# A change to a kernel

A Trainium2 kernel in raw Bass. Each change is traced through the code before it is run; then its result is given, and at the end why.

## The inputs

From the reference program:

~~~python
kernel_name = 'mk_seq_preln_d1_jaxref_r8_221f88'
~~~

The reference program's inputs, by name, type and shape:

~~~text
L0_attn_x: float32 [4, 1024, 128]
L0_attn_dn_g: float32 [128]
L0_attn_dn_b: float32 [128]
L0_attn_gates_w: float32 [128, 384]
L0_attn_gates_b: float32 [384]
L0_attn_lr_w: float32 [128, 1]
L0_attn_lr_b: float32 [1]
L0_attn_out_w: float32 [128, 128]
L0_attn_out_b: float32 [128]
L0_attn_mn_g: float32 [128]
L0_attn_mn_b: float32 [128]
L0_attn_w1: float32 [128, 128]
L0_attn_b1: float32 [128]
L0_attn_w2: float32 [128, 128]
L0_attn_b2: float32 [128]
L0_ffn_gate_w: float32 [8, 128]
L0_ffn_expert_w: float32 [8, 128, 128]
~~~

## The kernel

This version passes the check below. Parts that the changes do not touch are left out, as marked.

~~~python
from contextlib import ExitStack
import concourse.bass as bass
from concourse import mybir
P = 128
Q = 32
EPS = 1e-5
ALU = mybir.AluOpType
ACT = mybir.ActivationFunctionType
AX_X = mybir.AxisListType.X
F32 = mybir.dt.float32
I32 = mybir.dt.int32
def delta_block_kernel(
    nc: bass.Bass,
    x: bass.AP, dn_g: bass.AP, dn_b: bass.AP, gates_w: bass.AP, gates_b: bass.AP,
    lr_w: bass.AP, lr_b: bass.AP, out_w: bass.AP, out_b: bass.AP,
    mn_g: bass.AP, mn_b: bass.AP, w1: bass.AP, b1: bass.AP, w2: bass.AP, b2: bass.AP,
    gate_w: bass.AP, expert_w: bass.AP,
    out: bass.AP,
):
    NS, L, C = x.shape
    E, F, _ = expert_w.shape
    T = L // P
    NB = P // Q
    TN = T * NS
    VW = C + 1
    EH = E // 2
# ... lines 27 to 29 left out
    with ExitStack() as ctx:
        def sb(name, shape, dtype=F32):
            return ctx.enter_context(nc.sbuf_tensor(name, shape, dtype))
        def sem(name):
            return ctx.enter_context(nc.semaphore(name))
        ps = ctx.enter_context(nc.psum_tensor("ps", [P, 8, 512], F32))
        def tiles(bank):
            return ps[:, bank, :].rearrange("p (n c) -> p n c", n=NS)
        def rows(t):
            return t.rearrange("p n c -> p (n c)")
        ident = sb("ident", [P, P])
        cent = sb("cent", [P, P])
        epsc = sb("epsc", [P, 1])
        wq, wqT, wk = sb("wq", [P, C]), sb("wqT", [P, C]), sb("wk", [P, C])
# ... lines 44 to 54 left out
        ewT, ewC = sb("ewT", [P, E, F]), sb("ewC", [P, E, F])
        x_all = sb("x_all", [P, T, NS, C])
        h_all = sb("h_all", [P, T, NS, C])
        xnT_all = sb("xnT_all", [P, T, NS, P])
# ... lines 59 to 96 left out
        x_loaded = [sem(f"x_loaded{t}") for t in range(T)]
        k_loaded, v_loaded, g_loaded, w_loaded, e_loaded = (sem("k_loaded"), sem("v_loaded"), sem("g_loaded"),
                                                            sem("w_loaded"), sem("e_loaded"))
        zeroed, ident_ready, cent_ready, xi_ready, consts_ready, cleared = (sem("zeroed"), sem("ident_ready"), sem("cent_ready"),
                                                                   sem("xi_ready"), sem("consts_ready"), sem("cleared"))
        stats_done, mv_done, ab_done, sd_done = sem("stats_done"), sem("mv_done"), sem("ab_done"), sem("sd_done")
        rr_done, nb_done = sem("rr_done"), sem("nb_done")
        xh_pool, xh_act, xT_mm, xnT_ready = sem("xh_pool"), sem("xh_act"), sem("xT_mm"), sem("xnT_ready")
        kT_mm, kT_ready, v_mm, v_ready = sem("kT_mm"), sem("kT_ready"), sem("v_mm"), sem("v_ready")
        k_mm, k_ready, g_mm, g_ready, gd_done, last_gd = (sem("k_mm"), sem("k_ready"), sem("g_mm"), sem("g_ready"),
                                                          sem("gd_done"), sem("last_gd"))
        h_ready, xb2_ready = sem("h_ready"), sem("xb2_ready")
        lt_done, rd_done, nkl_done, xi_set, elim = (sem("lt_done"), sem("rd_done"), sem("nkl_done"), sem("xi_set"),
                                                    sem("elim"))
        dT_done, d_done, nk_done = sem("dT_done"), sem("d_done"), sem("nk_done")
        wT_mm, wT_ready, ewT_mm, ewT_ready, ewI_ready = (sem("wT_mm"), sem("wT_ready"), sem("ewT_mm"), sem("ewT_ready"),
                                                         sem("ewI_ready"))
        ewC_mm, ewC_ready, bqB_ready = sem("ewC_mm"), sem("ewC_ready"), sem("bqB_ready")
        tt_set, tt_first, da_set = sem("tt_set"), sem("tt_first"), sem("da_set")
        ya_mm, yb_mm, ya_ready, yb_ready = sem("ya_mm"), sem("yb_mm"), sem("ya_ready"), sem("yb_ready")
        za_mm, zb_mm, za_ready, zb_ready = sem("za_mm"), sem("zb_mm"), sem("za_ready"), sem("zb_ready")
        y64_mm, y64_ready, t12_mm, t12_ready = sem("y64_mm"), sem("y64_ready"), sem("t12_mm"), sem("t12_ready")
        ks_mm, rv_ready, w_mm, w_ready, lrw_ready = (sem("ks_mm"), sem("rv_ready"), sem("w_mm"), sem("w_ready"),
                                                     sem("lrw_ready"))
        s_mm, s_ready, m_mm = sem("s_mm"), sem("s_ready"), sem("m_mm")
        mT_ready, mw_mm, mw_ready, cb_mm, cb_ready, gn_mm, gn_ready = (
            sem("mT_ready"), sem("mw_mm"), sem("mw_ready"), sem("cb_mm"), sem("cb_ready"), sem("gn_mm"), sem("gn_ready"))
        dl_mm, hcb_ready, h2_ready, xb_ready = sem("dl_mm"), sem("hcb_ready"), sem("h2_ready"), sem("xb_ready")
        hst_done, hmv_done, hsd_done, hrr_done, hnb_done = (sem("hst_done"), sem("hmv_done"), sem("hsd_done"),
                                                            sem("hrr_done"), sem("hnb_done"))
        tn_ready, tT_mm, tT_ready = sem("tn_ready"), sem("tT_mm"), sem("tT_ready")
        hid_mm, hid_ready, out_mm, x1_ready = sem("hid_mm"), sem("hid_ready"), sem("out_mm"), sem("x1_ready")
        x1T_mm, x1T_ready, gate_mm, max_done, mask_ready = (sem("x1T_mm"), sem("x1T_ready"), sem("gate_mm"),
                                                            sem("max_done"), sem("mask_ready"))
        xst_done, xmv_done, xsd_done, xrr_done = sem("xst_done"), sem("xmv_done"), sem("xsd_done"), sem("xrr_done")
        ex_mm, picked, default_set, scaled, added, stored = (sem("ex_mm"), sem("picked"), sem("default_set"), sem("scaled"), sem("added"),
                                                  sem("stored"))
        last_added = sem("last_added")
        block = ctx.enter_context(nc.Block())
        def earlier(eng, semaphore, value):
            if value > 0:
                eng.wait_ge(semaphore, value)
        def diagonal(t):
            return t[:, :, :].rearrange("p a b -> p (a b)")[:, 0:Q * Q:Q + 1]
        @block.sync
        def _(sp):
            for t in range(2):
                sp.dma_start(x_all[:, t], x_v[:, t]).then_inc(x_loaded[t], 16)
            for dst, src in ((wvl[:, 0:C], gates_w[:, 2 * C:3 * C]), (wvl[:, C:VW], lr_w),
                             (bv[:, :], gates_b[2 * C:3 * C].partition_broadcast(P)),
                             (lrb[:, :], lr_b.partition_broadcast(P))):
                sp.dma_start(dst, src).then_inc(v_loaded, 16)
            for t in range(2, T):
                sp.dma_start(x_all[:, t], x_v[:, t]).then_inc(x_loaded[t], 16)
            for dst, src in ((b2s[:, :], b2.partition_broadcast(P)), (wq[:, :], gates_w[:, 0:C]), (wo[:, :], out_w),
                             (w1s[:, :], w1), (w2s[:, :], w2), (bo[:, :], out_b.partition_broadcast(P)),
                             (mng, mn_g.unsqueeze(1)), (mnb, mn_b.unsqueeze(1)), (b1c, b1.unsqueeze(1)),
                             (bqc, gates_b[0:C].unsqueeze(1))):
                sp.dma_start(dst, src).then_inc(w_loaded, 16)
            sp.dma_start(gw[:, :], gate_w).then_inc(e_loaded, 16)
            sp.dma_start(ew[:, :, :], expert_w.rearrange("e f h -> f e h")).then_inc(e_loaded, 16)
            for t in range(T - 1):
                sp.wait_ge(added, t + 1)
                sp.dma_start(out_v[:, t], x_all[:, t]).then_inc(stored, 16)
            for half in range(2):
                sp.wait_ge(last_added, half + 1)
                n = slice(2 * half, 2 * half + 2)
                sp.dma_start(out_v[:, T - 1, n], x_all[:, T - 1, n]).then_inc(stored, 16)
            sp.wait_ge(stored, 16 * (T + 1))
        @block.gpsimd
        def _(pool):
            nc.gpsimd.memset(ident[:], 0.0).then_inc(zeroed, 1)
            pool.wait_ge(zeroed, 1)
            nc.gpsimd.affine_select(out=ident[:], in_=ident[:], compare_op=ALU.not_equal, fill=1.0, base=0,
                                    pattern=[[-1, P]], channel_multiplier=1).then_inc(ident_ready, 1)
            nc.gpsimd.memset(epsc[:], EPS).then_inc(consts_ready, 1)
            nc.gpsimd.memset(xi[:], 0.0).then_inc(xi_ready, 1)
            nc.gpsimd.memset(cent[:], 1.0 / C).then_inc(zeroed, 1)
            def xh_(t):
                s = t % 2
                pool.wait_ge(rr_done, t + 1)
                earlier(pool, xT_mm, t - 1)
                for n in range(2):
                    nc.gpsimd.tensor_scalar(xh[s][:, n], x_all[:, t, n], mv[:, 0, t, n, 0:1], rr[:, t, 1, n:n + 1],
                                            ALU.subtract, ALU.mult).then_inc(xh_pool, 1)
            def blocks(t):
                pool.wait_ge(g_ready, t + 1)
                pool.wait_ge(xh_pool, 2 * min(t + 3, T))
                pool.wait_ge(cleared, t + 1)
                for b in range(NB):
                    r = slice(Q * b, Q * b + Q)
                    earlier(pool, gd_done, NB * t + b)
                    nc.gpsimd.tensor_copy(gd_all[r, :, t * NS:t * NS + NS].rearrange("p c n -> p n c"),
                                          gg_all[r, t, :, Q * b:Q * b + Q]).then_inc(gd_done, 1)
            def clear(t):
                earlier(pool, gd_done, NB * t)
                nc.gpsimd.memset(tt_all[:, t], 0.0).then_inc(cleared, 1)
            xh_(0)
            xh_(1)
            for t in range(T):
                clear(t)
                if t + 2 < T:
                    xh_(t + 2)
                if t < T - 1:
                    blocks(t)
            for s in range(2):
                nc.gpsimd.memset(da[s][:], 0.0).then_inc(cleared, 1)
            pool.wait_ge(zeroed, 2)
            pool.wait_ge(ident_ready, 1)
            nc.gpsimd.tensor_tensor(cent[:], ident[:], cent[:], ALU.subtract).then_inc(cent_ready, 1)
            pool.wait_ge(ewT_ready, 1)
            nc.gpsimd.tensor_tensor(ewT[:], ewT[:], ident[:, :].unsqueeze(1).broadcast_to([P, E, F]),
                                    ALU.add).then_inc(ewI_ready, 1)
            pool.wait_ge(w_loaded, 16 * 10)
            for t in range(T):
                pool.wait_ge(h_ready, t + 1)
                nc.gpsimd.tensor_tensor(x_all[:, t], x_all[:, t], b2s[:, :].unsqueeze(1).broadcast_to([P, NS, C]),
                                        ALU.add).then_inc(xb2_ready, 1)
            def tt_(t, of):
                for j, b in enumerate(of):
                    r = slice(Q * b, Q * b + Q)
                    if j == 0 and t > 1:
                        pool.wait_ge(da_set, (NB - 1) * t)
                    earlier(pool, tt_set, j if t == 0 else 2 + NB * (t - 1) + j)
                    nc.gpsimd.tensor_copy(tt_all[r, t, :, Q * b:Q * b + Q],
                                          dT_all[r, :, t * NS:t * NS + NS].rearrange("p r n -> p n r")).then_inc(tt_set, 1)
            def da_(t):
                earlier(pool, t12_mm, t - 1)
                pool.wait_ge(tt_set, 2 + NB * t)
                for b in range(NB - 1):
                    r = slice(Q * b, Q * b + Q)
                    pool.wait_ge(da_set, (NB - 1) * t + b)
                    nc.gpsimd.tensor_copy(da[t % 2][r, :, Q * (b % 2):Q * (b % 2) + Q],
                                          d_all[r, :, t * NS:t * NS + NS].rearrange("p r n -> p n r")).then_inc(da_set, 1)
            pool.wait_ge(cleared, T + 2)
            pool.wait_ge(xb2_ready, T)
            pool.wait_ge(dT_done, 1)
            tt_(0, (1, 3))
            tt_(1, range(NB))
            pool.wait_ge(d_done, 1)
            for t in range(1, T):
                da_(t)
                if t + 1 < T:
                    tt_(t + 1, range(NB))
            pool.wait_ge(cb_ready, 1)
            pool.wait_ge(da_set, (NB - 1) * T)
            def hcb_(t):
                nc.gpsimd.tensor_tensor(h_all[:, t], h_all[:, t], cb[:], ALU.add).then_inc(hcb_ready, 1)
            def xb_(t):
                pool.wait_ge(h2_ready, t + 1)
                nc.gpsimd.tensor_tensor(x_all[:, t], x_all[:, t], h_all[:, t], ALU.add).then_inc(xb_ready, 1)
            def add_(t):
                pool.wait_ge(scaled, t + 1)
                nc.gpsimd.tensor_tensor(x_all[:, t], x_all[:, t], sel[t % 2], ALU.add).then_inc(added, 1)
            hcb_(0)
            hcb_(1)
            xb_(0)
            xb_(1)
            for t in range(T):
                if t + 2 < T:
                    hcb_(t + 2)
                if t > 0:
                    add_(t - 1)
                if t + 2 < T:
                    xb_(t + 2)
        @block.scalar
        def _(act):
            for dst, src in ((dng, dn_g.unsqueeze(1)), (dnb, dn_b.unsqueeze(1))):
                act.dma_start(dst, src).then_inc(g_loaded, 16)
            for dst, src in ((wk[:, :], gates_w[:, C:2 * C]), (bkc, gates_b[C:2 * C].unsqueeze(1))):
                act.dma_start(dst, src).then_inc(k_loaded, 16)
            def root(t):
                act.wait_ge(ab_done, t + 1)
                nc.scalar.activation(sd[:, t], ab[:, t], ACT.Sqrt).then_inc(sd_done, 1)
            def xh_(t):
                act.wait_ge(nb_done, t + 1)
                earlier(act, xT_mm, t - 1)
                for n in range(2, NS):
                    last = nc.scalar.activation(xh[t % 2][:, n], x_all[:, t, n], ACT.Identity, bias=nb[:, t, 1, n:n + 1],
                                                scale=rr[:, t, 1, n:n + 1])
                last.then_inc(xh_act, 1)
            def xnT_(t):
                act.wait_ge(xT_mm, t + 1)
                nc.scalar.activation(rows(xnT_all[:, t]), ps[:, 0, :], ACT.Identity, bias=dnb, scale=dng).then_inc(xnT_ready, 1)
            def kT_(t):
                act.wait_ge(kT_mm, t + 1)
                nc.scalar.activation(rows(kT_all[:, t]), ps[:, 1, :], ACT.Identity, bias=bkc).then_inc(kT_ready, 1)
            def k_(t):
                act.wait_ge(k_mm, t + 1)
                nc.scalar.copy(rows(k_all[:, t]), ps[:, 4, :]).then_inc(k_ready, 1)
            def gg_(t):
                act.wait_ge(g_mm, t + 1)
                if t == T - 1:
                    for b in range(2):
                        r = slice(Q * b, Q * b + Q)
                        nc.scalar.copy(gd_all[r, :, t * NS:t * NS + NS].rearrange("p c n -> p n c"),
                                       tiles(5 + t % 2)[r, :, Q * b:Q * b + Q]).then_inc(last_gd, 1)
                    act.wait_ge(last_gd, NB)
                nc.scalar.copy(rows(gg_all[:, t]), ps[:, 5 + t % 2, :]).then_inc(g_ready, 1)
            def h_(t):
                for n in range(NS):
                    last = nc.scalar.activation(h_all[:, t, n], x_all[:, t, n], ACT.Identity, bias=nb[:, t, 0, n:n + 1],
                                                scale=rr[:, t, 0, n:n + 1])
                last.then_inc(h_ready, 1)
# ... lines 301 to 318 left out
            nc.scalar.activation(nkl[:], diagonal(lt), ACT.Sqrt).then_inc(nkl_done, 1)
            act.wait_ge(wT_mm, 1)
            nc.scalar.copy(wqT[:], ps[:, 0, 0:C])
            nc.scalar.copy(gwT[:], ps[:, 0, C:C + E]).then_inc(wT_ready, 1)
            for q in range(2):
                act.wait_ge(ewT_mm, q + 1)
                last = nc.scalar.copy(ewT[:, EH * q:EH * q + EH, :].rearrange("p e f -> p (e f)"), ps[:, 1 + q, :])
            last.then_inc(ewT_ready, 1)
            h_(0)
            h_(1)
            act.wait_ge(ewC_mm, 3)
            nc.scalar.copy(gwC[:], ps[:, 0, 0:E])
            for q in range(2):
# ... lines 332 to 335 left out
            def ya(t):
                act.wait_ge(ya_mm, t + 1)
                nc.scalar.copy(yT[t % 2][0:Q].rearrange("p n c -> p (n c)"), ps[0:Q, 5, 0:NS * Q]).then_inc(ya_ready, 1)
            def za(t):
                act.wait_ge(za_mm, t + 1)
                nc.scalar.mul(tt_all[0:Q, t, :, Q:2 * Q], ps[0:Q, 5, NS * Q:2 * NS * Q].rearrange("p (n c) -> p n c", n=NS), -1.0)
                nc.scalar.mul(da[t % 2][Q:2 * Q, :, 0:Q],
                              ps[Q:2 * Q, 5, 2 * NS * Q:3 * NS * Q].rearrange("p (n c) -> p n c", n=NS), -1.0).then_inc(za_ready, 1)
            def y64_(t):
                act.wait_ge(y64_mm, t + 1)
                nc.scalar.copy(rows(y64[t % 2][:, :, :]), ps[0:2 * Q, 7, 0:2 * NS * Q]).then_inc(y64_ready, 1)
            def w_(t, n):
                act.wait_ge(w_mm, t * NS + n + 1)
                nc.scalar.copy(ww[:, n, 0:C], ps[:, n, C:2 * C]).then_inc(w_ready, 1)
            def lrw(t, n):
                act.wait_ge(w_ready, t * NS + n + 1)
                at = t * NS + n
                nc.scalar.mul(ww[:, n, C:2 * C], ww[:, n, 0:C], lr_all[:, at:at + 1]).then_inc(lrw_ready, 1)
# ... lines 354 to 377 left out
            act.wait_ge(m_mm, 1)
            nc.scalar.copy(rows(mT[:, :, :]), ps[:, 4, :]).then_inc(mT_ready, 1)
            act.wait_ge(mw_mm, 1)
            nc.scalar.copy(rows(mw[:, :, :]), ps[:, 5, :]).then_inc(mw_ready, 1)
            act.wait_ge(gn_mm, 1)
            nc.scalar.copy(rows(gn[:, :, :]), ps[:, 7, :]).then_inc(gn_ready, 1)
            def hroot(t):
                act.wait_ge(hmv_done, NS * (t + 1))
                nc.scalar.activation(sd2[:, 0, t], mv[:, 1, t, :, 1], ACT.Sqrt, bias=epsc[:, 0:1]).then_inc(hsd_done, 1)
            def xroot(t):
                act.wait_ge(xmv_done, t + 1)
                nc.scalar.activation(sd2[:, 1, t], mv[:, 2, t, :, 1], ACT.Sqrt, bias=epsc[:, 0:1]).then_inc(xsd_done, 1)
            def tn_(t, of):
                act.wait_ge(hnb_done, t + 1)
                earlier(act, tT_mm, t - 1)
                for n in of:
                    nc.scalar.activation(tn[t % 2][:, n], h_all[:, t, n], ACT.Identity, bias=nb2[:, t, n:n + 1],
                                         scale=rr2[:, 0, t, n:n + 1]).then_inc(tn_ready, 1)
            def tT_(t):
                act.wait_ge(tT_mm, t + 1)
                earlier(act, hid_mm, t - 1)
                nc.scalar.activation(rows(tT[t % 2]), ps[:, 1, :], ACT.Identity, bias=mnb, scale=mng).then_inc(tT_ready, 1)
            def hid_(t):
                act.wait_ge(hid_mm, t + 1)
                earlier(act, out_mm, t - 1)
                nc.scalar.activation(rows(hid[t % 2]), ps[:, 2, :], ACT.Relu, bias=b1c).then_inc(hid_ready, 1)
            def x1T_(t):
                act.wait_ge(x1T_mm, t + 1)
                nc.scalar.copy(rows(x1T[t % 2]), ps[:, 1, :]).then_inc(x1T_ready, 1)
            def default(t, pair):
                act.wait_ge(ex_mm, 4 * t + 2 * pair + 1)
                earlier(act, added, t - 1)
                nc.scalar.copy(sel[t % 2][:, 2 * pair:2 * pair + 2], ps[:, 4:6, 0:F]).then_inc(default_set, 1)
            def scale(t):
                act.wait_ge(picked, 2 * (E - 1) * (t + 1))
                act.wait_ge(xrr_done, t + 1)
                for n in range(NS):
                    last = nc.scalar.mul(sel[t % 2][:, n], sel[t % 2][:, n], rr2[:, 1, t, n:n + 1])
                last.then_inc(scaled, 1)
            hroot(0)
            tn_(0, range(NS))
            tT_(0)
            hroot(1)
            hid_(0)
            tn_(1, range(NS))
            x1T_(0)
            for t in range(T):
                if t + 1 < T:
                    tT_(t + 1)
                default(t, 0)
                if t > 0:
                    scale(t - 1)
                if t + 1 < T:
                    hid_(t + 1)
                xroot(t)
                default(t, 1)
                if t + 1 < T:
                    x1T_(t + 1)
                if t + 2 < T:
                    hroot(t + 2)
                    tn_(t + 2, range(NS))
        @block.vector
        def _(dve):
            def moments(which, t, src, of_stats, of_mv):
                for n in range(NS):
                    last = nc.vector.bn_stats(st[:, which, t, n], src[:, t, n])
                last.then_inc(of_stats, 1)
                dve.wait_ge(of_stats, t + 1)
                for n in range(NS):
                    last = nc.vector.bn_aggr(mv[:, which, t, n], st[:, which, t, n])
                last.then_inc(of_mv, 1)
            def stats(t):
                dve.wait_ge(x_loaded[t], 16)
                moments(0, t, x_all, stats_done, mv_done)
                dve.wait_ge(mv_done, t + 1)
                nc.vector.tensor_scalar(ab[:, t, 0], mv[:, 0, t, :, 1], EPS, None, ALU.add)
                nc.vector.tensor_scalar(ab[:, t, 1], mv[:, 0, t, :, 1], 1.0 + EPS, EPS * EPS, ALU.mult, ALU.add).then_inc(ab_done, 1)
            def scale(t):
                dve.wait_ge(sd_done, t + 1)
                nc.vector.reciprocal(rr[:, t], sd[:, t]).then_inc(rr_done, 1)
                dve.wait_ge(rr_done, t + 1)
                nc.vector.scalar_tensor_tensor(nb[:, t], mv[:, 0, t, :, 0].unsqueeze(1).broadcast_to([P, 2, NS]), -1.0, rr[:, t],
                                               ALU.mult, ALU.mult).then_inc(nb_done, 1)
            def v_(t):
                dve.wait_ge(v_mm, t + 1)
                pv = ps[:, 2:4, 0:2 * VW].rearrange("p b (n c) -> p b n c", n=2)
                nc.vector.tensor_tensor(v_all[:, t].rearrange("p (b n) c -> p b n c", b=2), pv[:, :, :, 0:C],
                                        bv[:, :].unsqueeze(1).unsqueeze(1).broadcast_to([P, 2, 2, C]), ALU.add)
                nc.vector.tensor_scalar(lr_all[:, t * NS:t * NS + NS].rearrange("p (b n) -> p b n", b=2), pv[:, :, :, C],
                                        lrb[:, 0:1], None, ALU.add).then_inc(v_ready, 1)
            stats(0)
            scale(0)
# ... lines 470 to 479 left out
            for b in (2, 3):
                r = slice(Q * b, Q * b + Q)
                nc.vector.tensor_copy(gd_all[r, :, (T - 1) * NS:T * NS].rearrange("p c n -> p n c"),
                                      tiles(5 + (T - 1) % 2)[r, :, Q * b:Q * b + Q]).then_inc(last_gd, 1)
            dve.wait_ge(gd_done, NB * (T - 1))
            dve.wait_ge(last_gd, NB)
            nc.vector.transpose(lt[:].rearrange("p c r -> p (c r)"), gd_all[:].rearrange("p c t -> p (c t)")).then_inc(lt_done, 1)
            dve.wait_ge(lt_done, 1)
            dve.wait_ge(xi_ready, 1)
            nc.vector.reciprocal(rd[:], diagonal(lt)).then_inc(rd_done, 1)
            dve.wait_ge(rd_done, 1)
            nc.vector.tensor_tensor(lts[:], lt[:], rd[:].unsqueeze(1).broadcast_to([P, Q, Q]), ALU.mult).then_inc(elim, 1)
            nc.vector.tensor_copy(diagonal(xi), rd[:]).then_inc(elim, 1)
            done, sub_at = 2, [2, 2]
            for j in range(Q - 1):
                m, w = Q - 1 - j, j + 1
                top = m if m * w < 2 * Q else (m + 1) // 2
                halves = [(half, lo, hi) for half, lo, hi in ((0, j + 1, j + 1 + top), (1, j + 1 + top, Q)) if hi > lo]
                mul_at, mul = [0, 0], {}
                for half, lo, hi in halves:
                    mul[half] = prod[:, half * (Q * Q // 2):half * (Q * Q // 2) + (hi - lo) * w].rearrange("p (i k) -> p i k", k=w)
                    dve.wait_ge(elim, sub_at[half])
                    nc.vector.tensor_tensor(mul[half], lts[:, j, lo:hi].unsqueeze(2).broadcast_to([P, hi - lo, w]),
                                            xi[:, j, 0:w].unsqueeze(1).broadcast_to([P, hi - lo, w]),
                                            ALU.mult).then_inc(elim, 1)
                    done += 1
                    mul_at[half] = done
                for half, lo, hi in halves:
                    dve.wait_ge(elim, mul_at[half])
                    nc.vector.tensor_tensor(xi[:, lo:hi, 0:w], xi[:, lo:hi, 0:w], mul[half], ALU.subtract).then_inc(elim, 1)
                    done += 1
                    sub_at[half] = done
                sub_at[1] = max(sub_at)
            dve.wait_ge(elim, done)
            nc.vector.transpose(dT_all[:].rearrange("p r t -> p (r t)"), xi[:].rearrange("p r c -> p (r c)")).then_inc(dT_done, 1)
            nc.vector.transpose(d_all[:], xi[:].rearrange("p r c -> p c r")).then_inc(d_done, 1)
# ... lines 516 to 519 left out
            for b in range(NB - 1):
                r = slice(Q * b, Q * b + Q)
                nc.vector.tensor_copy(da[0][r, :, Q * (b % 2):Q * (b % 2) + Q],
                                      d_all[r, :, 0:NS].rearrange("p r n -> p n r")).then_inc(da_set, 1)
            def yb(t):
                dve.wait_ge(yb_mm, t + 1)
                nc.vector.tensor_copy(yT[t % 2][2 * Q:3 * Q].rearrange("p n c -> p (n c)"),
                                      ps[2 * Q:3 * Q, 6, 0:NS * Q]).then_inc(yb_ready, 1)
            def zb(t):
                dve.wait_ge(zb_mm, t + 1)
                nc.vector.tensor_scalar(tt_all[2 * Q:3 * Q, t, :, 3 * Q:4 * Q],
                                        ps[2 * Q:3 * Q, 6, NS * Q:2 * NS * Q].rearrange("p (n c) -> p n c", n=NS), -1.0, None,
                                        ALU.mult).then_inc(zb_ready, 1)
            def t12(t):
                dve.wait_ge(t12_mm, t + 1)
                nc.vector.tensor_scalar(tt_all[0:2 * Q, t, :, 2 * Q:4 * Q],
                                        ps[0:2 * Q, 7, 2 * NS * Q:4 * NS * Q].rearrange("p (n c) -> p n c", n=NS), -1.0, None,
                                        ALU.mult).then_inc(t12_ready, 1)
            def rv_(t, n):
                at = t * NS + n
                if t == 0:
                    nc.vector.tensor_scalar(rv[:, n], v_all[:, t, n], nk_all[:, at:at + 1], None, ALU.mult).then_inc(rv_ready, 1)
                else:
                    dve.wait_ge(ks_mm, at - NS + 1)
                    nc.vector.scalar_tensor_tensor(rv[:, n], v_all[:, t, n], nk_all[:, at:at + 1], ps[:, n, 0:C],
                                                   ALU.mult, ALU.subtract).then_inc(rv_ready, 1)
            def s_(t, n):
                dve.wait_ge(s_mm, t * NS + n + 1)
                if t == 0:
                    nc.vector.tensor_copy(sm[:, n], ps[:, n, 2 * C:3 * C]).then_inc(s_ready, 1)
                else:
                    nc.vector.tensor_tensor(sm[:, n], ps[:, n, 2 * C:3 * C], sm[:, n], ALU.add).then_inc(s_ready, 1)
            dve.wait_ge(nk_done, 1)
            for n in range(NS):
# ... lines 554 to 557 left out
            for t in range(T):
# ... lines 559 to 561 left out
                if t + 1 < T:
# ... lines 563 to 566 left out
                    t12(t + 1)
            nc.vector.tensor_copy(bqB[:], bqc.broadcast_to([P, P])).then_inc(bqB_ready, 1)
            dve.wait_ge(cb_mm, 1)
            nc.vector.tensor_tensor(cb[:], tiles(6), bo[:, :].unsqueeze(1).broadcast_to([P, NS, C]), ALU.add).then_inc(cb_ready, 1)
            def h2_(t):
                dve.wait_ge(dl_mm, t + 1)
                dve.wait_ge(hcb_ready, t + 1)
                nc.vector.tensor_tensor(h_all[:, t], tiles(0), h_all[:, t], ALU.add).then_inc(h2_ready, 1)
            def hstats(t, of=range(NS)):
                dve.wait_ge(h2_ready, t + 1)
                for n in of:
                    last = nc.vector.bn_stats(st[:, 1, t, n], h_all[:, t, n])
                last.then_inc(hst_done, len(of))
            def haggr(t, of=range(NS)):
                dve.wait_ge(hst_done, NS * (t + 1))
                for n in of:
                    last = nc.vector.bn_aggr(mv[:, 1, t, n], st[:, 1, t, n])
                last.then_inc(hmv_done, len(of))
            def hscale(t):
                dve.wait_ge(hsd_done, t + 1)
                nc.vector.reciprocal(rr2[:, 0, t], sd2[:, 0, t]).then_inc(hrr_done, 1)
            def hbias(t):
                dve.wait_ge(hrr_done, t + 1)
                nc.vector.scalar_tensor_tensor(nb2[:, t], mv[:, 1, t, :, 0], -1.0, rr2[:, 0, t], ALU.mult,
                                               ALU.mult).then_inc(hnb_done, 1)
            def x1_(t):
                dve.wait_ge(out_mm, t + 1)
                dve.wait_ge(xb_ready, t + 1)
                nc.vector.tensor_tensor(x_all[:, t], tiles(2), x_all[:, t], ALU.add).then_inc(x1_ready, 1)
            def xstats(t, of):
                dve.wait_ge(x1_ready, t + 1)
                for n in of:
                    last = nc.vector.bn_stats(st[:, 2, t, n], x_all[:, t, n])
                last.then_inc(xst_done, len(of))
            def xaggr(t):
                dve.wait_ge(xst_done, NS * (t + 1))
                for n in range(NS):
                    last = nc.vector.bn_aggr(mv[:, 2, t, n], st[:, 2, t, n])
                last.then_inc(xmv_done, 1)
            def xscale(t):
                dve.wait_ge(xsd_done, t + 1)
                nc.vector.reciprocal(rr2[:, 1, t], sd2[:, 1, t]).then_inc(xrr_done, 1)
            def choose(t):
                scores = ps[:, 3, 0:NS * E].rearrange("p (n e) -> p n e", n=NS)
                dve.wait_ge(gate_mm, t + 1)
                nc.vector.tensor_reduce(mx[t % 2][:], scores, AX_X, ALU.max).then_inc(max_done, 1)
                dve.wait_ge(max_done, t + 1)
                nc.vector.tensor_tensor(mask[t % 2][:], scores, mx[t % 2][:].unsqueeze(2).broadcast_to([P, NS, E]),
                                        ALU.is_equal).then_inc(mask_ready, 1)
            def pick(t, pair, j):
                e = j + 1
                half = e // EH
                b = 4 + 2 * half
                n = slice(2 * pair, 2 * pair + 2)
                if j == 0:
                    dve.wait_ge(mask_ready, t + 1)
                    dve.wait_ge(default_set, 2 * t + pair + 1)
                else:
                    dve.wait_ge(picked, (E - 1) * (2 * t + pair) + j)
                if j == 0 or e == EH:
                    dve.wait_ge(ex_mm, 4 * t + 2 * pair + half + 1)
                nc.vector.copy_predicated(
                    sel[t % 2][:, n], mask[t % 2][:, n, E - 1 - e].unsqueeze(2).broadcast_to([P, 2, F]),
                    ps[:, b:b + 2, (e % EH) * F:(e % EH) * F + F]).then_inc(picked, 1)
            for t in range(2):
                h2_(t)
                hstats(t)
                haggr(t)
                hscale(t)
                hbias(t)
            x1_(0)
            for t in range(T):
                nxt, far = t + 1 < T, t + 2 < T
                choose(t)
                pick(t, 0, 0)
                xstats(t, (0, 1))
                pick(t, 0, 1)
                xstats(t, (2, 3))
                pick(t, 0, 2)
                if far:
                    h2_(t + 2)
                pick(t, 0, 3)
                xaggr(t)
                pick(t, 0, 4)
                if far:
                    hstats(t + 2, (0, 1))
                pick(t, 0, 5)
                if far:
                    hstats(t + 2, (2, 3))
                pick(t, 0, 6)
                if nxt:
                    x1_(t + 1)
                pick(t, 1, 0)
                if far:
                    haggr(t + 2, (0, 1))
                pick(t, 1, 1)
                if far:
                    haggr(t + 2, (2, 3))
                pick(t, 1, 2)
                xscale(t)
                pick(t, 1, 3)
                if far:
                    hscale(t + 2)
                pick(t, 1, 4)
                if far:
                    hbias(t + 2)
                pick(t, 1, 5)
                pick(t, 1, 6)
            t = T - 1
            dve.wait_ge(xrr_done, T)
            for n in range(NS):
                dve.wait_ge(picked, (E - 1) * (2 * t + n // 2 + 1))
                last = nc.vector.scalar_tensor_tensor(x_all[:, t, n], sel[t % 2][:, n], rr2[:, 1, t, n:n + 1], x_all[:, t, n],
                                                      ALU.mult, ALU.add)
                if n % 2 == 1:
                    last.then_inc(last_added, 1)
        @block.tensor
        def _(pe):
            def turn(bank, src, ready):
                for n in range(NS):
                    last = nc.tensor.transpose(tiles(bank)[:, n], src(n), ident[:])
                last.then_inc(ready, 1)
            def four(bank, lhsT, rhs, ready):
                for n in range(NS):
                    last = nc.tensor.matmul(tiles(bank)[:, n], lhsT(n), rhs(n), start=True, stop=True)
                last.then_inc(ready, 1)
            def xT_(t):
                pe.wait_ge(xh_pool, 2 * t + 2)
                pe.wait_ge(xh_act, t + 1)
                earlier(pe, xnT_ready, t)
                turn(0, lambda n: xh[t % 2][:, n], xT_mm)
            def kT_(t):
                pe.wait_ge(xnT_ready, t + 1)
                earlier(pe, kT_ready, t)
                nc.tensor.matmul(ps[:, 1, :], wk[:], rows(xnT_all[:, t]), start=True, stop=True).then_inc(kT_mm, 1)
            def v_(t):
                earlier(pe, v_ready, t)
                for n in range(NS):
                    last = nc.tensor.matmul(ps[:, 2 + n // 2, VW * (n % 2):VW * (n % 2) + VW], xnT_all[:, t, n], wvl[:],
                                            start=True, stop=True)
                last.then_inc(v_mm, 1)
            def k_(t):
                pe.wait_ge(kT_ready, t + 1)
                earlier(pe, k_ready, t)
                turn(4, lambda n: kT_all[:, t, n], k_mm)
            def gram(t):
                earlier(pe, g_ready, t - 1)
                four(5 + t % 2, lambda n: kT_all[:, t, n], lambda n: kT_all[:, t, n], g_mm)
# ... lines 715 to 718 left out
            for t in range(T):
# ... lines 720 to 723 left out
                k_(t)
                gram(t)
            pe.wait_ge(w_loaded, 16 * 10)
            pe.wait_ge(e_loaded, 32)
            pe.wait_ge(v_ready, T)
            nc.tensor.transpose(ps[:, 0, 0:C], wq[:], ident[:])
            nc.tensor.transpose(ps[:, 0, C:C + E], gw[:], ident[0:E, 0:E]).then_inc(wT_mm, 1)
            for q in range(2):
                turn(1 + q, lambda n: ew[:, E - 1 - (EH * q + n)], ewT_mm)
            pe.wait_ge(k_ready, T)
            pe.wait_ge(cent_ready, 1)
            pe.wait_ge(wT_ready, 1)
            pe.wait_ge(ewI_ready, 1)
            nc.tensor.matmul(ps[:, 0, 0:E], cent[:], gwT[:], start=True, stop=True).then_inc(ewC_mm, 1)
            for q in range(2):
                nc.tensor.matmul(ps[:, 3 + q, :], cent[:], ewT[:, EH * q:EH * q + EH, :].rearrange("p e f -> p (e f)"),
                                 start=True, stop=True).then_inc(ewC_mm, 1)
            pe.wait_ge(ewC_ready, 1)
            pe.wait_ge(g_ready, T)
            def ya(t):
                pe.wait_ge(tt_set, 2 + NB * t)
                pe.wait_ge(tt_first, 1)
                earlier(pe, za_ready, t)
                earlier(pe, zb_ready, t)
                for bank, lo, ready in ((5, 0, ya_mm), (6, 2 * Q, yb_mm)):
                    hi = lo + Q
                    for n in range(NS):
                        last = nc.tensor.matmul(ps[lo:lo + Q, bank, n * Q:n * Q + Q], gg_all[hi:hi + Q, t, n, lo:lo + Q],
                                                tt_all[hi:hi + Q, t, n, hi:hi + Q], start=True, stop=True)
                    last.then_inc(ready, 1)
            def za(t):
                s = t % 2
                pe.wait_ge(da_set, (NB - 1) * (t + 1))
                pe.wait_ge(ya_ready, t + 1)
                for n in range(NS):
                    nc.tensor.matmul(ps[0:Q, 5, (NS + n) * Q:(NS + n + 1) * Q], da[s][0:Q, n, 0:Q], yT[s][0:Q, n],
                                     start=True, stop=True)
                for n in range(NS):
                    last = nc.tensor.matmul(ps[Q:2 * Q, 5, (2 * NS + n) * Q:(2 * NS + n + 1) * Q], yT[s][0:Q, n],
# ... lines 763 to 769 left out
            def y64_(t):
                pe.wait_ge(zb_ready, t + 1)
                earlier(pe, t12_ready, t)
                for n in range(NS):
                    last = nc.tensor.matmul(ps[0:2 * Q, 7, 2 * n * Q:2 * (n + 1) * Q], gg_all[2 * Q:4 * Q, t, n, 0:2 * Q],
                                            tt_all[2 * Q:4 * Q, t, n, 2 * Q:4 * Q], start=True, stop=True)
                last.then_inc(y64_mm, 1)
            def t12(t):
                pe.wait_ge(y64_ready, t + 1)
                pe.wait_ge(za_ready, t + 1)
                for n in range(NS):
                    last = nc.tensor.matmul(ps[0:2 * Q, 7, 2 * (NS + n) * Q:2 * (NS + n + 1) * Q], da[t % 2][0:2 * Q, n, :],
                                            y64[t % 2][:, n], start=True, stop=True)
                last.then_inc(t12_mm, 1)
            def ks(t, n):
                pe.wait_ge(s_ready, (t - 1) * NS + n + 1)
                nc.tensor.matmul(ps[:, n, 0:C], kT_all[:, t, n], sm[:, n], start=True, stop=True).then_inc(ks_mm, 1)
            def w_(t, n):
                pe.wait_ge(rv_ready, t * NS + n + 1)
                if n == 0:
                    pe.wait_ge(t12_ready, t + 1)
                nc.tensor.matmul(ps[:, n, C:2 * C], tt_all[:, t, n], rv[:, n], start=True, stop=True).then_inc(w_mm, 1)
            def s_(t, n):
                pe.wait_ge(w_ready, t * NS + n + 1)
                nc.tensor.matmul(ps[:, n, 2 * C:3 * C], k_all[:, t, n], ww[:, n, 0:C], start=True, stop=True).then_inc(s_mm, 1)
            def m_(t, n):
                pe.wait_ge(lrw_ready, t * NS + n + 1)
                last = nc.tensor.matmul(tiles(4)[:, n], ww[:, n, C:2 * C], k_all[:, t, n], start=t == 0 and n == 0,
                                        stop=t == T - 1, skip_group_check=True)
                if t == T - 1 and n == NS - 1:
                    last.then_inc(m_mm, 1)
# ... lines 801 to 824 left out
            pe.wait_ge(bqB_ready, 1)
            nc.tensor.matmul(ps[:, 6, :], bqB[:], rows(mw[:, :, :]), start=True, stop=True).then_inc(cb_mm, 1)
            nc.tensor.matmul(ps[:, 7, :], wqT[:], rows(mw[:, :, :]), start=True, stop=True).then_inc(gn_mm, 1)
            def delta(t):
                earlier(pe, h2_ready, t)
                four(0, lambda n: xnT_all[:, t, n], lambda n: gn[:, n], dl_mm)
            def tT_(t):
                pe.wait_ge(tn_ready, NS * (t + 1))
                earlier(pe, x1T_ready, t)
                turn(1, lambda n: tn[t % 2][:, n], tT_mm)
            def hid_(t):
                pe.wait_ge(tT_ready, t + 1)
                earlier(pe, x1_ready, t)
                nc.tensor.matmul(ps[:, 2, :], w1s[:], rows(tT[t % 2]), start=True, stop=True).then_inc(hid_mm, 1)
            def out_(t):
                pe.wait_ge(hid_ready, t + 1)
                four(2, lambda n: hid[t % 2][:, n], lambda n: w2s[:], out_mm)
            def x1T_(t):
                pe.wait_ge(x1_ready, t + 1)
                pe.wait_ge(tT_ready, t + 1)
                turn(1, lambda n: x_all[:, t, n], x1T_mm)
            def gate(t):
                pe.wait_ge(x1T_ready, t + 1)
                earlier(pe, mask_ready, t)
                for n in range(NS):
                    last = nc.tensor.matmul(ps[:, 3, n * E:n * E + E], x1T[t % 2][:, n], gwC[:], start=True, stop=True)
                last.then_inc(gate_mm, 1)
            def experts(t, pair, half):
                i = 2 * t + pair
                earlier(pe, picked, (E - 1) * i - (EH if half == 0 else 0))
                for n in range(2):
                    last = nc.tensor.matmul(ps[:, 4 + 2 * half + n, :], x1T[t % 2][:, 2 * pair + n],
                                            ewC[:, EH * half:EH * half + EH, :].rearrange("p e f -> p (e f)"),
                                            start=True, stop=True)
                last.then_inc(ex_mm, 1)
            pe.wait_ge(gn_ready, 1)
            pe.wait_ge(cb_ready, 1)
            delta(0)
            delta(1)
            tT_(0)
            hid_(0)
            out_(0)
            x1T_(0)
            gate(0)
            for t in range(T):
                if t + 1 < T:
                    tT_(t + 1)
                experts(t, 0, 0)
                if t + 1 < T:
                    hid_(t + 1)
                if t + 2 < T:
                    delta(t + 2)
                experts(t, 0, 1)
                if t + 1 < T:
                    out_(t + 1)
                experts(t, 1, 0)
                if t + 1 < T:
                    x1T_(t + 1)
                experts(t, 1, 1)
                if t + 1 < T:
                    gate(t + 1)
_INS = ["x", "dn_g", "dn_b", "gates_w", "gates_b", "lr_w", "lr_b", "out_w", "out_b", "mn_g", "mn_b", "w1", "b1", "w2", "b2"]
def kernel(**inputs):
    import numpy as _np
# ... lines 889 to 893 left out
    for name in [f"L0_attn_{n}" for n in _INS] + ["L0_ffn_gate_w", "L0_ffn_expert_w"]:
        a = _np.ascontiguousarray(inputs[name])
        arrays[f"in_{name}_dram"] = a
        args.append(nc.dram_tensor(f"in_{name}_dram", a.shape, _mybir.dt.from_np(a.dtype), kind="ExternalInput").ap())
    shape = inputs["L0_attn_x"].shape
    args.append(nc.dram_tensor("out_dram", shape, _mybir.dt.float32, kind="ExternalOutput").ap())
# ... lines 900 to 903 left out
~~~

## The check

Each version is built for the chip and then run in the instruction-level simulator with its race detector on. The run must end, and the outputs must be finite and agree with the reference within bounds. A version can fail by a data race, a semaphore race, a deadlock, NaN or inf, wrong values, a read of memory that it has not written, or a refusal by the build. The simulator fills memory that was never written with NaN and refuses most reads of bytes that still belong to an earlier tile.

## Change 1, to the kernel above

~~~diff
--- before.py
+++ after.py
@@ -4,6 +4,7 @@
 P = 128
 Q = 32
 EPS = 1e-5
+FILL = ((14, 9),)
 ALU = mybir.AluOpType
 ACT = mybir.ActivationFunctionType
 AX_X = mybir.AxisListType.X
@@ -109,8 +110,7 @@
         lt_done, rd_done, nkl_done, xi_set, elim = (sem("lt_done"), sem("rd_done"), sem("nkl_done"), sem("xi_set"),
                                                     sem("elim"))
         dT_done, d_done, nk_done = sem("dT_done"), sem("d_done"), sem("nk_done")
-        wT_mm, wT_ready, ewT_mm, ewT_ready, ewI_ready = (sem("wT_mm"), sem("wT_ready"), sem("ewT_mm"), sem("ewT_ready"),
-                                                         sem("ewI_ready"))
+        wT_mm, wT_ready, ewT_mm, ewT_ready = (sem("wT_mm"), sem("wT_ready"), sem("ewT_mm"), sem("ewT_ready"))
         ewC_mm, ewC_ready, bqB_ready = sem("ewC_mm"), sem("ewC_ready"), sem("bqB_ready")
         tt_set, tt_first, da_set = sem("tt_set"), sem("tt_first"), sem("da_set")
         ya_mm, yb_mm, ya_ready, yb_ready = sem("ya_mm"), sem("yb_mm"), sem("ya_ready"), sem("yb_ready")
@@ -132,6 +132,11 @@
         ex_mm, picked, default_set, scaled, added, stored = (sem("ex_mm"), sem("picked"), sem("default_set"), sem("scaled"), sem("added"),
                                                   sem("stored"))
         last_added = sem("last_added")
+        def parts(j):
+            m, w = Q - 1 - j, j + 1
+            top = m if m * w < 2 * Q else (m + 1) // 2
+            return [(half, lo, hi) for half, lo, hi in ((0, j + 1, j + 1 + top), (1, j + 1 + top, Q)) if hi > lo]
+        elim_at = [2 + sum(2 * len(parts(i)) for i in range(j + 1)) for j in range(Q - 1)]
         block = ctx.enter_context(nc.Block())
         def earlier(eng, semaphore, value):
             if value > 0:
@@ -204,11 +209,7 @@
             pool.wait_ge(zeroed, 2)
             pool.wait_ge(ident_ready, 1)
             nc.gpsimd.tensor_tensor(cent[:], ident[:], cent[:], ALU.subtract).then_inc(cent_ready, 1)
-            pool.wait_ge(ewT_ready, 1)
-            nc.gpsimd.tensor_tensor(ewT[:], ewT[:], ident[:, :].unsqueeze(1).broadcast_to([P, E, F]),
-                                    ALU.add).then_inc(ewI_ready, 1)
-            pool.wait_ge(w_loaded, 16 * 10)
-            for t in range(T):
+            def xb2_(t):
                 pool.wait_ge(h_ready, t + 1)
                 nc.gpsimd.tensor_tensor(x_all[:, t], x_all[:, t], b2s[:, :].unsqueeze(1).broadcast_to([P, NS, C]),
                                         ALU.add).then_inc(xb2_ready, 1)
@@ -229,7 +230,8 @@
                     nc.gpsimd.tensor_copy(da[t % 2][r, :, Q * (b % 2):Q * (b % 2) + Q],
                                           d_all[r, :, t * NS:t * NS + NS].rearrange("p r n -> p n r")).then_inc(da_set, 1)
             pool.wait_ge(cleared, T + 2)
-            pool.wait_ge(xb2_ready, T)
+            pool.wait_ge(cent_ready, 1)
+            pool.wait_ge(w_loaded, 16 * 10)
             pool.wait_ge(dT_done, 1)
             tt_(0, (1, 3))
             tt_(1, range(NB))
@@ -238,8 +240,13 @@
                 da_(t)
                 if t + 1 < T:
                     tt_(t + 1, range(NB))
+                pool.wait_ge(tt_set, 2 + NB * min(t + 1, T - 1))
+                pool.wait_ge(da_set, (NB - 1) * (t + 1))
+                xb2_(t)
+                pool.wait_ge(xb2_ready, t)
+            xb2_(0)
             pool.wait_ge(cb_ready, 1)
-            pool.wait_ge(da_set, (NB - 1) * T)
+            pool.wait_ge(xb2_ready, T)
             def hcb_(t):
                 nc.gpsimd.tensor_tensor(h_all[:, t], h_all[:, t], cb[:], ALU.add).then_inc(hcb_ready, 1)
             def xb_(t):
@@ -251,14 +258,15 @@
             hcb_(0)
             hcb_(1)
             xb_(0)
+            hcb_(2)
             xb_(1)
             for t in range(T):
+                if t + 3 < T:
+                    hcb_(t + 3)
                 if t + 2 < T:
-                    hcb_(t + 2)
+                    xb_(t + 2)
                 if t > 0:
                     add_(t - 1)
-                if t + 2 < T:
-                    xb_(t + 2)
         @block.scalar
         def _(act):
             for dst, src in ((dng, dn_g.unsqueeze(1)), (dnb, dn_b.unsqueeze(1))):
@@ -421,21 +429,25 @@
             hid_(0)
             tn_(1, range(NS))
             x1T_(0)
+            hroot(2)
             for t in range(T):
                 if t + 1 < T:
                     tT_(t + 1)
+                if t + 2 < T:
+                    tn_(t + 2, (0, 1))
                 default(t, 0)
+                if t + 1 < T:
+                    hid_(t + 1)
+                if t + 2 < T:
+                    tn_(t + 2, (2, 3))
                 if t > 0:
                     scale(t - 1)
-                if t + 1 < T:
-                    hid_(t + 1)
                 xroot(t)
                 default(t, 1)
                 if t + 1 < T:
                     x1T_(t + 1)
-                if t + 2 < T:
-                    hroot(t + 2)
-                    tn_(t + 2, range(NS))
+                if t + 3 < T:
+                    hroot(t + 3)
         @block.vector
         def _(dve):
             def moments(which, t, src, of_stats, of_mv):
@@ -492,9 +504,7 @@
             nc.vector.tensor_copy(diagonal(xi), rd[:]).then_inc(elim, 1)
             done, sub_at = 2, [2, 2]
             for j in range(Q - 1):
-                m, w = Q - 1 - j, j + 1
-                top = m if m * w < 2 * Q else (m + 1) // 2
-                halves = [(half, lo, hi) for half, lo, hi in ((0, j + 1, j + 1 + top), (1, j + 1 + top, Q)) if hi > lo]
+                w, halves = j + 1, parts(j)
                 mul_at, mul = [0, 0], {}
                 for half, lo, hi in halves:
                     mul[half] = prod[:, half * (Q * Q // 2):half * (Q * Q // 2) + (hi - lo) * w].rearrange("p (i k) -> p i k", k=w)
@@ -635,41 +645,46 @@
                 hscale(t)
                 hbias(t)
             x1_(0)
-            for t in range(T):
-                nxt, far = t + 1 < T, t + 2 < T
+            h2_(2)
+            hstats(2)
+            haggr(2)
+            for t in range(T):
+                nxt, ahead, far = t + 1 < T, t + 2 < T, t + 3 < T
                 choose(t)
+                if ahead:
+                    hscale(t + 2)
                 pick(t, 0, 0)
+                if ahead:
+                    hbias(t + 2)
                 xstats(t, (0, 1))
                 pick(t, 0, 1)
                 xstats(t, (2, 3))
                 pick(t, 0, 2)
                 if far:
-                    h2_(t + 2)
+                    h2_(t + 3)
                 pick(t, 0, 3)
                 xaggr(t)
                 pick(t, 0, 4)
                 if far:
-                    hstats(t + 2, (0, 1))
+                    hstats(t + 3, (0, 1))
                 pick(t, 0, 5)
-                if far:
-                    hstats(t + 2, (2, 3))
-                pick(t, 0, 6)
                 if nxt:
                     x1_(t + 1)
+                pick(t, 0, 6)
+                if far:
+                    hstats(t + 3, (2,))
                 pick(t, 1, 0)
                 if far:
-                    haggr(t + 2, (0, 1))
+                    hstats(t + 3, (3,))
                 pick(t, 1, 1)
                 if far:
-                    haggr(t + 2, (2, 3))
+                    haggr(t + 3, (0, 1))
                 pick(t, 1, 2)
                 xscale(t)
                 pick(t, 1, 3)
                 if far:
-                    hscale(t + 2)
+                    haggr(t + 3, (2, 3))
                 pick(t, 1, 4)
-                if far:
-                    hbias(t + 2)
                 pick(t, 1, 5)
                 pick(t, 1, 6)
             t = T - 1
@@ -733,13 +748,19 @@
             pe.wait_ge(k_ready, T)
             pe.wait_ge(cent_ready, 1)
             pe.wait_ge(wT_ready, 1)
-            pe.wait_ge(ewI_ready, 1)
+            pe.wait_ge(ewT_ready, 1)
             nc.tensor.matmul(ps[:, 0, 0:E], cent[:], gwT[:], start=True, stop=True).then_inc(ewC_mm, 1)
             for q in range(2):
                 nc.tensor.matmul(ps[:, 3 + q, :], cent[:], ewT[:, EH * q:EH * q + EH, :].rearrange("p e f -> p (e f)"),
-                                 start=True, stop=True).then_inc(ewC_mm, 1)
+                                 start=True, stop=False)
+                nc.tensor.matmul(ps[:, 3 + q, :], cent[:], ident[:, :].unsqueeze(1).broadcast_to([P, EH, F]),
+                                 start=False, stop=True).then_inc(ewC_mm, 1)
             pe.wait_ge(ewC_ready, 1)
             pe.wait_ge(g_ready, T)
+            for j, count in FILL:
+                pe.wait_ge(elim, elim_at[j])
+                for _ in range(count):
+                    nc.tensor.matmul(ps[:, 0, :], wk[:], rows(xnT_all[:, 0]), start=True, stop=True)
             def ya(t):
                 pe.wait_ge(tt_set, 2 + NB * t)
                 pe.wait_ge(tt_first, 1)
@@ -863,6 +884,7 @@
             delta(1)
             tT_(0)
             hid_(0)
+            delta(2)
             out_(0)
             x1T_(0)
             gate(0)
@@ -872,8 +894,8 @@
                 experts(t, 0, 0)
                 if t + 1 < T:
                     hid_(t + 1)
-                if t + 2 < T:
-                    delta(t + 2)
+                if t + 3 < T:
+                    delta(t + 3)
                 experts(t, 0, 1)
                 if t + 1 < T:
                     out_(t + 1)
~~~

### Trace

1. Hunks in order.
 - `FILL = ((14, 9),)` is a new constant.
 - `ewI_ready` is dropped. `parts(j)` and `elim_at` are new host-side helpers.
 - GpSimd: the in-place `ewT += ident` and its `ewT_ready` wait go. The `b2s` adds become `xb2_(t)`, placed inside the `da_`/`tt_` loop.
 - GpSimd tail: `hcb_(2)` moves early, then `hcb_(t + 3)`, `xb_(t + 2)`, `add_(t - 1)`.
 - ScalarE tail: `hroot(2)` goes before the loop, `tn_(t + 2, ...)` is split around `default(t, 0)`, and `hid_` and `scale` swap.
 - VectorE elimination uses `parts(j)`. The VectorE tail runs `h2_/hstats/haggr` one tile further ahead, and moves `hscale` and `hbias`.
 - TensorE: two accumulating matmuls into banks 3 and 4, filler matmuls into bank 0, and `delta` one tile further ahead.

2. Sizes. `NB` = 4. The vector transposes exchange `Q` and `T * NS` inside 32-wide blocks, and `tiles` splits 512 columns into `NS` pieces of `C`. This fits `NS` = 4, `T` = 8, with `EH` = 4 and `E` = 8 to fill one bank of 512.

3. Is `elim_at` the value VectorE reaches? VectorE starts at `done` = 2 and adds one for each multiply and one for each subtract, so 2 per entry of `parts(j)`. `elim_at[14]` sums the entries for j = 0..14 and adds 2, which is `done` after trip 14. For j = 0, m·w = 31 < 64 gives one part and `elim_at[0]` = 4, matching two increments. The wait can be met, and all increments come from one engine.

4. May the filler write bank 0 then? The last reader is ScalarE's `nc.scalar.copy(gwC[:], ps[:, 0, 0:E])`. TensorE waits `ewC_ready` before the filler; its increment is in left-out lines, though ScalarE's queue is strict FIFO and the `gwC` copy comes before those lines. The operands `wk` and `xnT_all[:, 0]` were read by `kT_` long before. The next bank-0 user is `w_(0, 0)` on TensorE itself with `start=True`, and matmuls complete in program order per the Trainium skill's TensorE page. Nothing is wrong in the printed lines.

5. Does the split product keep `ewC`? Formerly it was `cent.T @ (ewT + ident)`. Now `start=True, stop=False` on `ewT` is followed by `start=False` on `ident` repeated `EH` times, into the same bank with nothing between. The PSUM page says the second adds where bits are set, and the first set all of them. `ewC_mm` still reaches 1 + 2 = 3. `ident` is final, since `cent_ready` follows `ident_ready`. The moving operand has 4×128 = 512 columns with a zero step; the Trainium skill does not say that such a pattern is refused. TensorE now waits `ewT_ready` directly, and GpSimd no longer touches `ewT`.

6. `xb2_` counts. At t = 1: after `tt_(0)` (2) , `tt_(1)` (4) and `tt_(2)` (4), `tt_set` = 10 = 2 + 4·2, and `da_set` = 3 + 3 = 6 = 3·2. `xb2_(1)` makes `xb2_ready` 1, and the wait asks for 1. At t = 4 the waits are 22, 15 and then 4. At t = 7: `tt_set` asks 2 + 28 = 30, `da_set` 24, `xb2_ready` 7, then `xb2_(0)` gives 8. Each is reached. The wait for `w_loaded` at 160 still precedes the first read of `b2s`. Each `xb2_(t)` still waits `h_ready` t + 1. The old code waited for all eight `h_ready` before `tt_(0)`, so ScalarE's `h_` calls cannot need the GpSimd `tt_` work.

7. Prelude of the tail. TensorE: `delta(0)`, `delta(1)`, `tT_(0)`, `hid_(0)`, `delta(2)`. `delta(2)` waits `h2_ready` 2, given by `h2_(1)`, which precedes `hscale(1)` on VectorE. GpSimd issues `hcb_(2)` after `xb_(0)`, needing `h2_ready` 1. VectorE then runs `x1_(0)`, `h2_(2)`, `hstats(2)`, `haggr(2)`, making `hmv_done` 12, and ScalarE's `hroot(2)` waits exactly 12. The prelude gets through.

8. ScalarE, trip t = 0: `tT_(1)`, then `tn_(2, (0, 1))`, then `default(0, 0)`. `tn_` begins with `act.wait_ge(hnb_done, t + 1)`, here 3. `hnb_done` is raised only by `hbias`. `hbias(0)` and `hbias(1)` in the prelude give 2, so the third must come from `hbias(2)`.

9. VectorE, trip t = 0: `choose(0)`, `hscale(2)`, `pick(0, 0, 0)`, and only then `hbias(2)`. `pick` with j = 0 does `dve.wait_ge(default_set, 2 * t + pair + 1)`, here 1. Who raises `default_set`? Only `default(t, pair)` on ScalarE, and the first call is `default(0, 0)`.

10. Can anything break that loop? ScalarE stands at `hnb_done >= 3` with `default(0, 0)` behind it. VectorE stands at `default_set >= 1` with `hbias(2)` behind it. Each engine has one in-order stream, and no other engine increments either semaphore. `hscale(2)` does run, since `hsd_done` reaches 3 from `hroot(2)`, but it only raises `hrr_done`. The cycle is therefore closed: `tn_(2)` needs `hbias(2)`, which needs `pick(0,0,0)`, which needs `default(0,0)`, which is behind `tn_(2)`.

11. Does the run surely get there? Before it ScalarE needs `x1T_(0)` and `tT_(1)`. `tn_(1)` has `hnb_done` 2, TensorE's `tT_(1)` has `tn_ready` 8 and `x1T_ready` 1, so `tT_mm` reaches 2 and `hid_mm` needs only be above zero. TensorE goes on through `experts(0, 0, 0)`, so `ex_mm` is not what holds things. The stop comes in the first trip, on every schedule.

12. Remaining places. GpSimd in trip t orders `hcb_(t+3)`, `xb_(t+2)`, `add_(t-1)`. At t = 0, `xb_(2)` needs `h2_ready` 3, already raised in the VectorE prelude. At t = 5, `xb_(7)` needs `h2_(7)`, issued by VectorE at trip 4. `delta(t + 3)` waits for `h2_ready` t + 3, which guards bank 0 against the VectorE read. No race shows before the stop.

13. Weighing. The accumulation, filler and `xb2_` changes hold on the printed lines. The circular wait between `tn_(2, (0, 1))` and `pick(0, 0, 0)` is certain and comes before any output is stored. The forecast is that the run stops with engines waiting on each other.

Verdict before the run: it deadlocks (chance of passing: 3 in 100).

### Result

The version deadlocked.

~~~text
DeadlockException: Deadlock detected!
simulate(): machine quiescent with 41 timeline(s) still parked — deadlock:
  core 0 I-1672: parked on SemWait { wait: SyncWait { sync_type: semaphore, id: 213, ant_name: Some("default_set"), wait_mode: sem_ge_imm, wait_value: Some(1), wait_reg: None }, receive_overhead_ns: 11 }
  core 0 I-3071: parked on SemWait { wait: SyncWait { sync_type: semaphore, id: 199, ant_name: Some("hid_ready"), wait_mode: sem_ge_imm, wait_value: Some(2), wait_reg: None }, receive_overhead_ns: 29 }
  core 0 I-407: parked on SemWait { wait: SyncWait { sync_type: semaphore, id: 188, ant_name: Some("h2_ready"), wait_mode: sem_ge_imm, wait_value: Some(4), wait_reg: None }, receive_overhead_ns: 35 }
[cut]
~~~

## Trying a fix

Steps 8 to 10 found it: I-1672, `default_set` at 1, is VectorE's `pick(0, 0, 0)`. `hid_ready` at 2 is TensorE's `out_(1)` and `h2_ready` at 4 GpSimd's `xb_(3)`, both downstream. The repair must put `hbias(t + 2)` before that pick, keeping the early `tn_`.

~~~diff
--- before.py
+++ after.py
@@ -654,7 +654,7 @@
                 if ahead:
                     hscale(t + 2)
-                pick(t, 0, 0)
                 if ahead:
                     hbias(t + 2)
+                pick(t, 0, 0)
                 xstats(t, (0, 1))
                 pick(t, 0, 1)
~~~

`hbias(t + 2)` then needs only `hrr_done` from `hscale(t + 2)`, whose `hroot(t + 2)` ScalarE issued before trip t. So `tn_` and `default(t, 0)` can go on, and `hid_(t + 1)` follows. No count changes: `hst_done` still gains 4 per tile and `hmv_done` 4. The remaining risk is a race that the stop hid in the longer lead of `delta`; for the filler, the accumulating pair and this lead, the printed waits cover each. Chance of passing: 88 in 100.

The patched version passed the check.

The run confirms that the stop is gone and that nothing it hid fails the check; the patched version was not run on a chip. The swap cures the fault, adds no wait, and keeps the split `tn_` and the longer lead. It gives up only `pick(t, 0, 0)` between `hscale` and `hbias`. "the printed waits cover each" is too strong: the filler's bank rests on `ewC_ready`, whose increment is in left-out lines.

## Why change 1 failed

The deciding rule comes from the code and two pages of the Trainium skill, "Trainium Architecture — The Big Picture" and "PSUM — Partial Sum Buffer": each engine has its own instruction stream, and the ScalarE and VectorE queues are strict FIFO. Before the change, `tn_(t + 2, range(NS))` stood after both calls of `default` in its trip, so every pick that came before `hbias(t + 2)` could finish. A chip would hang too (not run), as the hang guide lists unsatisfiable waits among causes.

The trace in hindsight. The forecast was right, and by the true cause; steps 8 to 10 decided it.

One side remark is false. Step 11 says "`hid_mm` needs only be above zero". For `tT_(1)` the call is `earlier(act, hid_mm, t - 1)` with value 0, and `earlier` issues no wait at 0, so nothing is needed.

Step 4 rests partly on the left-out lines that raise `ewC_ready` and on the main loop of TensorE, which is only partly printed. The patched version keeps the filler, the accumulating pair and the `xb2_` order, and its pass settles in the simulator the doubts left in steps 4 to 6. No run tested those hunks alone.

To carry over. When work is moved on an in-order engine, check for each wait concerned that its increment is not issued behind a wait that needs, directly or through other engines, something the waiting engine issues later. Here that meant comparing `tn_(t + 2, (0, 1))` before `default(t, 0)` with `hbias(t + 2)` after `pick(t, 0, 0)`.
